# Self-attention output projection recast as row-tiled matmul rounds over four PSUM banks, with its residual adds and store order rescheduled

A Trainium2 kernel in Tile, reviewed for correctness before it was run.

## The reference

~~~python
import numpy as np
import jax
import jax.numpy as jnp
def _softmax(x, axis=-1):
    return jax.nn.softmax(x, axis=axis)
def _gelu(x):
    return jax.nn.gelu(x, approximate=True)
def _silu(x):
    return jax.nn.silu(x)
def _sigmoid(x):
    return jax.nn.sigmoid(x)
def _layernorm(x, axis=-1, eps=1e-05):
    m = jnp.mean(x, axis=axis, keepdims=True)
    v = jnp.var(x, axis=axis, keepdims=True)
    return (x - m) / jnp.sqrt(v + eps)
def _scatter_add(tgt, idx, src, axis=0):
    return tgt.at[idx].add(src)
def _segment_sum(src, seg, n):
    return jax.ops.segment_sum(src, seg, n)
kernel_name = 'mk_xattn_seq_d1_seqx_r4_c0a098'
def setup_inputs(seed: int=0):
    np.random.seed(seed)
    _w = jnp.asarray
    def _rec_inputs():
        import jax
        import jax.numpy as jnp
        _rk = jax.random.key(seed)
        x = 7.22e-05 + 1 * jax.random.normal(jax.random.fold_in(_rk, 1), (2, 1024, 256), jnp.float32)
        _lenS = 1024 - jax.random.randint(jax.random.fold_in(_rk, 7), (2,), 0, max(1, 1024 // 4) + 1, jnp.int32)
        _lenS2 = 154 - jax.random.randint(jax.random.fold_in(_rk, 8), (2,), 0, max(1, 154 // 4) + 1, jnp.int32)
        _ctx_768P = jax.random.normal(jax.random.fold_in(_rk, 11), (2, 16, 192), jnp.float32)
        _ctx_768c = jax.random.dirichlet(jax.random.fold_in(_rk, 511), 0.3 * jnp.ones((16,), jnp.float32), (2, 154))
        _ctx_768t = jnp.einsum('bsk,bkd->bsd', _ctx_768c, _ctx_768P)
        _ctx_768t = _ctx_768t * jax.lax.rsqrt(jnp.mean(jnp.square(_ctx_768t)) + 1e-12) * 0.953939
        ctx_768 = -0.00055796 + 0.999787 * (_ctx_768t + 0.3 * jax.random.normal(jax.random.fold_in(_rk, 611), (2, 154, 192), jnp.float32))
        return (x, ctx_768)
    x, ctx_768 = _rec_inputs()
    def _L0_xattn_setup():
        import jax, jax.numpy as jnp
        import numpy as np
        D_MODEL = 256
        D_COND = 192
        N_HEADS = 16
        D_HEAD = 64
        D_ATTN = N_HEADS * D_HEAD
        D_FF = 4 * D_MODEL
        def _layernorm(x, g, b, eps=1e-05):
            mu = jnp.mean(x, axis=-1, keepdims=True)
            var = jnp.var(x, axis=-1, keepdims=True)
            return (x - mu) * jax.lax.rsqrt(var + eps) * g + b
        def _attention(xq, xkv, wq, wk, wv, wo, bo):
            B, S, _ = xq.shape
            T = xkv.shape[1]
            q = (xq @ wq).reshape(B, S, N_HEADS, D_HEAD)
            k = (xkv @ wk).reshape(B, T, N_HEADS, D_HEAD)
            v = (xkv @ wv).reshape(B, T, N_HEADS, D_HEAD)
            scale = D_HEAD ** (-0.5)
            attn = jnp.einsum('bihd,bjhd->bhij', q, k) * scale
            attn = jax.nn.softmax(attn, axis=-1)
            out = jnp.einsum('bhij,bjhd->bihd', attn, v).reshape(B, S, D_ATTN)
            return out @ wo + bo
        key = jax.random.key(seed)
        ks = jax.random.split(key, 16)
        B, S, T = (8, 256, 64)
        n = jax.random.normal
        inp = {'x': n(ks[0], (B, S, D_MODEL), jnp.float32), 'cond_emb': n(ks[1], (B, T, D_COND), jnp.float32), 'ln1_g': jnp.ones((D_MODEL,), jnp.float32), 'ln1_b': jnp.zeros((D_MODEL,), jnp.float32), 'ln2_g': jnp.ones((D_MODEL,), jnp.float32), 'ln2_b': jnp.zeros((D_MODEL,), jnp.float32), 'ln3_g': jnp.ones((D_MODEL,), jnp.float32), 'ln3_b': jnp.zeros((D_MODEL,), jnp.float32), 'sa_wq': n(ks[2], (D_MODEL, D_ATTN), jnp.float32) * D_MODEL ** (-0.5), 'sa_wk': n(ks[3], (D_MODEL, D_ATTN), jnp.float32) * D_MODEL ** (-0.5), 'sa_wv': n(ks[4], (D_MODEL, D_ATTN), jnp.float32) * D_MODEL ** (-0.5), 'sa_wo': n(ks[5], (D_ATTN, D_MODEL), jnp.float32) * D_ATTN ** (-0.5), 'sa_bo': jnp.zeros((D_MODEL,), jnp.float32), 'ca_wq': n(ks[6], (D_MODEL, D_ATTN), jnp.float32) * D_MODEL ** (-0.5), 'ca_wk': n(ks[7], (D_COND, D_ATTN), jnp.float32) * D_COND ** (-0.5), 'ca_wv': n(ks[8], (D_COND, D_ATTN), jnp.float32) * D_COND ** (-0.5), 'ca_wo': n(ks[9], (D_ATTN, D_MODEL), jnp.float32) * D_ATTN ** (-0.5), 'ca_bo': jnp.zeros((D_MODEL,), jnp.float32), 'ff_w1': n(ks[10], (D_MODEL, 2 * D_FF), jnp.float32) * D_MODEL ** (-0.5), 'ff_b1': jnp.zeros((2 * D_FF,), jnp.float32), 'ff_w2': n(ks[11], (D_FF, D_MODEL), jnp.float32) * D_FF ** (-0.5), 'ff_b2': jnp.zeros((D_MODEL,), jnp.float32)}
        return inp
    _L0_xattn_all = _L0_xattn_setup()
    _L0_xattn_in = {k: v for k, v in _L0_xattn_all.items() if k in ('ln1_g', 'ln1_b', 'ln2_g', 'ln2_b', 'ln3_g', 'ln3_b', 'sa_wq', 'sa_wk', 'sa_wv', 'sa_wo', 'sa_bo', 'ca_wq', 'ca_wk', 'ca_wv', 'ca_wo', 'ca_bo', 'ff_w1', 'ff_b1', 'ff_w2', 'ff_b2')}
    del _L0_xattn_all
    return {'x': x, 'ctx_768': ctx_768, 'L0_xattn_ln1_g': _L0_xattn_in['ln1_g'], 'L0_xattn_ln1_b': _L0_xattn_in['ln1_b'], 'L0_xattn_ln2_g': _L0_xattn_in['ln2_g'], 'L0_xattn_ln2_b': _L0_xattn_in['ln2_b'], 'L0_xattn_ln3_g': _L0_xattn_in['ln3_g'], 'L0_xattn_ln3_b': _L0_xattn_in['ln3_b'], 'L0_xattn_sa_wq': _L0_xattn_in['sa_wq'], 'L0_xattn_sa_wk': _L0_xattn_in['sa_wk'], 'L0_xattn_sa_wv': _L0_xattn_in['sa_wv'], 'L0_xattn_sa_wo': _L0_xattn_in['sa_wo'], 'L0_xattn_sa_bo': _L0_xattn_in['sa_bo'], 'L0_xattn_ca_wq': _L0_xattn_in['ca_wq'], 'L0_xattn_ca_wk': _L0_xattn_in['ca_wk'], 'L0_xattn_ca_wv': _L0_xattn_in['ca_wv'], 'L0_xattn_ca_wo': _L0_xattn_in['ca_wo'], 'L0_xattn_ca_bo': _L0_xattn_in['ca_bo'], 'L0_xattn_ff_w1': _L0_xattn_in['ff_w1'], 'L0_xattn_ff_b1': _L0_xattn_in['ff_b1'], 'L0_xattn_ff_w2': _L0_xattn_in['ff_w2'], 'L0_xattn_ff_b2': _L0_xattn_in['ff_b2']}
def reference(x, ctx_768, L0_xattn_ln1_g, L0_xattn_ln1_b, L0_xattn_ln2_g, L0_xattn_ln2_b, L0_xattn_ln3_g, L0_xattn_ln3_b, L0_xattn_sa_wq, L0_xattn_sa_wk, L0_xattn_sa_wv, L0_xattn_sa_wo, L0_xattn_sa_bo, L0_xattn_ca_wq, L0_xattn_ca_wk, L0_xattn_ca_wv, L0_xattn_ca_wo, L0_xattn_ca_bo, L0_xattn_ff_w1, L0_xattn_ff_b1, L0_xattn_ff_w2, L0_xattn_ff_b2):
    import jax
    import jax.numpy as jnp
    def _L0_xattn_ref(x, cond_emb, ln1_g, ln1_b, ln2_g, ln2_b, ln3_g, ln3_b, sa_wq, sa_wk, sa_wv, sa_wo, sa_bo, ca_wq, ca_wk, ca_wv, ca_wo, ca_bo, ff_w1, ff_b1, ff_w2, ff_b2):
        import jax, jax.numpy as jnp
        import numpy as np
        D_MODEL = 256
        D_COND = 192
        N_HEADS = 16
        D_HEAD = 64
        D_ATTN = N_HEADS * D_HEAD
        D_FF = 4 * D_MODEL
        def _layernorm(x, g, b, eps=1e-05):
            mu = jnp.mean(x, axis=-1, keepdims=True)
            var = jnp.var(x, axis=-1, keepdims=True)
            return (x - mu) * jax.lax.rsqrt(var + eps) * g + b
        def _attention(xq, xkv, wq, wk, wv, wo, bo):
            B, S, _ = xq.shape
            T = xkv.shape[1]
            q = (xq @ wq).reshape(B, S, N_HEADS, D_HEAD)
            k = (xkv @ wk).reshape(B, T, N_HEADS, D_HEAD)
            v = (xkv @ wv).reshape(B, T, N_HEADS, D_HEAD)
            scale = D_HEAD ** (-0.5)
            attn = jnp.einsum('bihd,bjhd->bhij', q, k) * scale
            attn = jax.nn.softmax(attn, axis=-1)
            out = jnp.einsum('bhij,bjhd->bihd', attn, v).reshape(B, S, D_ATTN)
            return out @ wo + bo
        h = _layernorm(x, ln1_g, ln1_b)
        x = _attention(h, h, sa_wq, sa_wk, sa_wv, sa_wo, sa_bo) + x
        h = _layernorm(x, ln2_g, ln2_b)
        x = _attention(h, cond_emb, ca_wq, ca_wk, ca_wv, ca_wo, ca_bo) + x
        h = _layernorm(x, ln3_g, ln3_b)
        p = h @ ff_w1 + ff_b1
        a, gate = (p[..., :D_FF], p[..., D_FF:])
        h = a * jax.nn.gelu(gate, approximate=False) @ ff_w2 + ff_b2
        return h + x
    x = _L0_xattn_ref(x, ctx_768, L0_xattn_ln1_g, L0_xattn_ln1_b, L0_xattn_ln2_g, L0_xattn_ln2_b, L0_xattn_ln3_g, L0_xattn_ln3_b, L0_xattn_sa_wq, L0_xattn_sa_wk, L0_xattn_sa_wv, L0_xattn_sa_wo, L0_xattn_sa_bo, L0_xattn_ca_wq, L0_xattn_ca_wk, L0_xattn_ca_wv, L0_xattn_ca_wo, L0_xattn_ca_bo, L0_xattn_ff_w1, L0_xattn_ff_b1, L0_xattn_ff_w2, L0_xattn_ff_b2)
    return x
_drawn_inputs = setup_inputs
def setup_inputs(seed=0):
    import zlib
    import numpy as np
    out = dict(_drawn_inputs(seed))
    spreads = {'L0_xattn_ln1_g': (1.0, 0.2),
     'L0_xattn_ln1_b': (0.0, 0.1),
     'L0_xattn_ln2_g': (1.0, 0.2),
     'L0_xattn_ln2_b': (0.0, 0.33),
     'L0_xattn_ln3_g': (1.0, 0.2),
     'L0_xattn_ln3_b': (0.0, 0.1),
     'L0_xattn_sa_bo': (0.0, 0.1),
     'L0_xattn_ca_bo': (0.0, 0.1),
     'L0_xattn_ff_b1': (0.0, 0.1),
     'L0_xattn_ff_b2': (0.0, 0.1)}
    factors = {}
    for name, (base, spread) in spreads.items():
        noise = np.random.default_rng([zlib.crc32(name.encode()), seed]).standard_normal(out[name].shape)
        drawn = base * np.exp(spread * noise) if base else spread * noise
        out[name] = jnp.asarray(drawn.astype(out[name].dtype))
    for name, factor in factors.items():
        out[name] = (out[name] * factor).astype(out[name].dtype)
    return out
~~~

## The kernel before

This version passed the check below.

Parts that the change does not touch are left out, as marked.

~~~python
from contextlib import ExitStack
import concourse.bass as bass
import concourse.tile as tile
from concourse import mybir
from concourse.masks import make_identity
from concourse._compat import with_exitstack
F32 = mybir.dt.float32
AF = mybir.ActivationFunctionType
ALU = mybir.AluOpType
AX = mybir.AxisListType
P = 128
EPS = 1e-5
@with_exitstack
def tile_transformer_block(ctx: ExitStack, tc: tile.TileContext, a: dict, out: bass.AP):
    nc = tc.nc
    x, cond = a["x"], a["ctx_768"]
    w = {k[len("L0_xattn_"):]: v for k, v in a.items() if k.startswith("L0_xattn_")}
    B, S, D = x.shape
    T, DC = cond.shape[1:]
    DA = w["sa_wq"].shape[1]
    DF = w["ff_w2"].shape[0]
    DH = 64
    NPAIR = DA // (2 * DH)
    NQ = 4
    HP = NPAIR // NQ
    NT = S // P
    GT = 4
    NG = NT // GT
    NC = D // P
    HR = P // 2
    NH = D // HR
    CC = DC // 2
    KP = T // 2
    KB = 32
    NB = -(-T // KB)
    VC = 2 * P
    HB = 512
    QG = 2 * KB
    TP = NB * KB
    NM = P // QG
    QH = S // 2
    GH = QH // QG
    NK = HB // KB
    TG = HB // T
    NF = DF // P
    SH = GH // 2
    TF = 2
    LAG = SH // 2
    scale = DH ** -0.5
    const = ctx.enter_context(tc.tile_pool(name="const", bufs=1))
    one = ctx.enter_context(tc.tile_pool(name="one", bufs=1))
    wpool = ctx.enter_context(tc.tile_pool(name="w", bufs=1))
    p2 = ctx.enter_context(tc.tile_pool(name="p2", bufs=2))
    small = ctx.enter_context(tc.tile_pool(name="small", bufs=4))
    pt_ = ctx.enter_context(tc.tile_pool(name="pt", bufs=2))
    pp_ = ctx.enter_context(tc.tile_pool(name="pp", bufs=7))
    ps_m = ctx.enter_context(tc.tile_pool(name="ps_m", bufs=2, space=bass.MemoryType.PSUM))
    ps_o = ctx.enter_context(tc.tile_pool(name="ps_o", bufs=2, space=bass.MemoryType.PSUM))
    dram = ctx.enter_context(tc.tile_pool(name="dram", bufs=1, space=bass.MemoryType.DRAM))
    scored = ExitStack()
    ps_s = scored.enter_context(tc.tile_pool(name="ps_s", bufs=2, space=bass.MemoryType.PSUM))
    def mm_tile(name):
        return ps_m.tile([P, HB], F32, tag="mm", name=name)
    def sum_tile(name):
        return ps_o.tile([P, HB], F32, tag="po", name=name)
    xt = {
        (b, g): const.tile([P, GT, D], F32, tag=f"x{b}{g}", name=f"x{b}{g}")
# ... lines 68 to 78 left out
    cols = const.tile([P, n_rows], F32, tag="cols", name="cols")
# ... lines 80 to 86 left out
    rows = pp_.tile([n_rows - n_cols, P], F32, tag="P", name="rows")
# ... lines 88 to 97 left out
    def load_bias(n):
        bias[n] = one.tile([P, D], F32, tag="bias", name=n)
        nc.sync.dma_start(out=bias[n], in_=w[n].partition_broadcast(P))
    def load_rows(pool, tag, name, src, p, queue=nc.sync):
        c = src.shape[0] // p
        t = pool.tile([p, c, src.shape[1]], F32, tag=tag, name=name)
        queue.dma_start(out=t, in_=src.rearrange("(c p) f -> p c f", p=p))
        return t
    def load_slice(name, c0, n, p):
# ... lines 107 to 109 left out
        t = wpool.tile(
# ... lines 111 to 127 left out
    def load_out(kind, b, g):
        t = wo[kind, b, g] = p2.tile([P, HP, D], F32, tag="wo", name=f"{kind}_wo{b}_{g}")
# ... lines 130 to 140 left out
    for b in range(B):
        cn.append(pp_.tile([KP, 2, DC], F32, tag="P", name=f"cn{b}"))
        nc.sync.dma_start(out=cn[b], in_=cond[b].rearrange("(t p) d -> p t d", p=KP))
    load_bias("sa_bo")
    power = const.tile([P, 2], F32, tag="power", name="power")
    nc.gpsimd.memset(power, -0.5)
    ident = const.tile([P, P], F32, tag="ident", name="ident")
    make_identity(nc, ident)
    ctxT = const.tile([CC, 2, B * TP], F32, tag="ctxT", name="ctxT")
    nc.gpsimd.memset(ctxT, 0.0)
    kT = const.tile([P, NPAIR, B * TP], F32, tag="kT", name="kT")
# ... lines 152 to 171 left out
    ends = const.tile([P, DA // 2], F32, tag="ends", name="ends")
# ... lines 173 to 175 left out
    def norm_pieces(kind, b, first=False):
# ... lines 177 to 181 left out
        def stats(t):
            if t == 0:
                st["hT"] = hT[kind, b] = p2.tile(
                    [P, nh, NC * S // nh], F32, tag="hT", name=f"hT_{ln}_{b}")
            if t % 2 == 0:
                st["mv", t] = small.tile([P, 2, 2], F32, tag="mv", name=f"mv_{ln}_{b}_{t}")
            s6 = small.tile([P, 6], F32, tag="st", name=f"st_{ln}_{b}_{t}")
            nc.vector.bn_stats(s6, xt[b, order[t] // GT][:, order[t] % GT, :])
            nc.vector.bn_aggr(st["mv", t // 2 * 2][:, t % 2, :], s6)
        def deviation(t):
            mv = st["mv", t]
            var = small.tile([P, 2], F32, tag="var", name=f"var_{ln}_{b}_{t}")
# ... lines 194 to 196 left out
            rstd = small.tile([P, 2], F32, tag="rstd", name=f"rstd_{ln}_{b}_{t}")
            nc.gpsimd.tensor_tensor(rstd, var, power, ALU.pow)
            st["rstd", t] = rstd
        def normalize(t):
            rstd = st["rstd", t]
            off = small.tile([P, 2], F32, tag="off", name=f"off_{ln}_{b}_{t}")
# ... lines 203 to 206 left out
            xn = pool.tile([P, nh, 2, D // nh], F32, tag=tag, name=f"xn_{ln}_{b}_{t}")
# ... lines 208 to 251 left out
    def add_biases(kind, b):
        bo = {"sa": "sa_bo", "ca": "ca_bo", "ff": "ff_b2"}[kind]
        def add(t):
            xs = xt[b, t // GT][:, t % GT, :]
            nc.gpsimd.tensor_tensor(xs, xs, bias[bo], ALU.add)
# ... lines 257 to 259 left out
    def norm_beside(kind, b):
# ... lines 261 to 268 left out
        for k in range(NT // n + 3):
# ... lines 270 to 275 left out
            if kind == "ca" and b == B - 1 or kind == "ff" and b < B - 1:
                parts = [[f for f in lag[k] if f[1] == turns] for turns in (True, False)]
            for fns in parts:
                if fns:
                    side.append(
                        (any(turns for _, turns in fns), needs, lambda fns=fns: step(fns)))
        if not narrow(kind, b):
            side.append((False, (), lambda: add_biases(kind, b)))
    def two_banks(name):
        return [mm_tile(f"{name}_{r}") for r in range(2)]
    def project_both(pq, wt, h, m, t0=0, n=S // 2, at=0):
        for c in range(NH):
            for f in range(0, P, m):
                for r in range(2):
                    own = slice(r * HR, (r + 1) * HR)
                    nc.tensor.matmul(
                        pq[r][f:f + m, at:at + n], lhsT=wt[own, c, f:f + m],
                        rhs=h[own, c, t0:t0 + n], start=(c == 0), stop=(c == NH - 1),
                        tile_position=(r * HR, f),
                    )
    def take_both(dst, pq, mul=None, t0=0, n=S // 2, shared=False):
        for r in range(2):
            k0, own = r * S // 2 + t0, pq[r][:, :n]
            if mul is not None:
                if shared and r:
                    nc.vector.tensor_scalar(
                        dst[:, k0:k0 + n], own, mul, 1.0, op0=ALU.mult, op1=ALU.mult)
                else:
# ... lines 304 to 307 left out
            if shared and r:
                nc.vector.tensor_copy(dk, own)
            else:
                nc.scalar.copy(dk, own)
    def project_self_values(v, pv, wt, h, i0, n, soon):
        for i in range(i0, i0 + n):
            for c in range(NH):
                for r in range(2):
                    own = slice(r * HR, (r + 1) * HR)
                    nc.tensor.matmul(
                        pv[r][:, i * P:(i + 1) * P], lhsT=h[own, c, i * P:(i + 1) * P],
                        rhs=wt[own, c, :], start=(c == 0), stop=(c == NH - 1),
                        tile_position=(r * HR, 0),
                    )
        def store():
            tiles = [slice(r * GT + i0, r * GT + i0 + n) for r in range(2)]
            for r in range(2):
                nc.scalar.copy(
                    v[:, tiles[r], 0, :],
                    pv[r][:, i0 * P:(i0 + n) * P].rearrange("p (t d) -> p t d", d=P))
            if i0 + n == GT:
                move()
        def other_half():
            nc.sync.dma_start(out=v[:QG, :, 1, :], in_=v[QG:, :, 0, :])
            nc.sync.dma_start(out=v[QG:, :, 1, :], in_=v[:QG, :, 0, :])
        def move():
            if soon:
                other_half()
            else:
                later.append(other_half)
        return store
    def costing(n, fn):
        fn.banks = n
        return fn
    def self_unit(b, pr):
        qk["sa", b, pr] = (
            p2.tile([P, S], F32, tag="QT", name=f"q_sa{b}_{pr}"),
            p2.tile([P, S], F32, tag="KT", name=f"k_sa{b}_{pr}"),
            pt_.tile([P, NT, 2, P], F32, tag="V", name=f"v_sa{b}_{pr}"),
        )
    def self_queries(b, pr, m=KB, t0=0):
        pq = two_banks(f"pq_sa{b}_{pr}")
        project_both(pq, wsl["sa", pr, "q"], hT["sa", b], m, t0, S // 2 - t0)
        return lambda: take_both(qk["sa", b, pr][0], pq, scale, t0, S // 2 - t0)
    def self_pieces(b, pr):
        def q():
            self_unit(b, pr)
            return self_queries(b, pr)
        def k():
            pk = two_banks(f"pk_sa{b}_{pr}")
            project_both(pk, wsl["sa", pr, "k"], hT["sa", b], KB)
            return lambda: take_both(qk["sa", b, pr][1], pk)
        return [costing(2, q), costing(2, k)] + value_pieces(b, pr, 1)
    def value_pieces(b, pr, parts, soon=True):
        n = GT // parts
        return [
            costing(2, lambda i=i: project_self_values(
                qk["sa", b, pr][2], two_banks(f"pv_sa{b}_{pr}_{i}"), wsl["sa", pr, "v"],
                hT["sa", b], i * n, n, soon))
            for i in range(parts)
        ]
    def out_piece(kind, b, g, t):
        o = oT[kind, b, g]
        py = spare["out"](f"py_{kind}{b}_{g}_{t}")
        for e in range(2):
            for i in range(HP):
                nc.tensor.matmul(
                    py[:, e * D:(e + 1) * D], lhsT=o[:, i, (t + e) * P:(t + e + 1) * P],
                    rhs=wo[kind, b, g][:, i, :], start=(i == 0), stop=(i == HP - 1),
                )
        xs = xt[b, t // GT][:, t % GT:t % GT + 2, :].rearrange("p t d -> p (t d)")
        def add():
            nc.vector.tensor_tensor(xs, py, xs, ALU.add)
            added.update((kind, b, g, t + e) for e in range(2))
        add.adds = True
        return add
    def out_order(kind):
        return [t for t in tile_order("ff" if kind == "ca" else "ca") if t % 2 == 0]
    def scores(u, q, k, g):
        sc = ps_s.tile([P, 2, HB], F32, tag="s", name=f"s_{u}")
        for a4 in range(4):
            a2, h = divmod(a4, 2)
            for j in range(2):
                r = slice(j * DH, (j + 1) * DH)
                c = g * QG + a2 * KB
                nc.tensor.matmul(
                    sc[a4 * KB:(a4 + 1) * KB, j, :], lhsT=q[r, c:c + KB],
                    rhs=k[r, h * HB:(h + 1) * HB], start=True, stop=True,
                    tile_position=(j * DH, a4 * KB),
                )
        return sc
    def maxima(sc, st, i):
        nc.vector.tensor_reduce(st[:, 0, 0, i, :], sc, AX.X, ALU.max, negate=True)
    def exponents(u, sc, st, i):
        pr = pp_.tile([P, 2, HB], F32, tag="P", name=f"p_{u}")
        for j in range(2):
            nc.scalar.activation(
                pr[:, j, :], sc[:, j, :], AF.Exp, bias=st[:, 0, 0, i, j:j + 1],
                accum_out=st[:, 0, 1, i, j:j + 1],
            )
        return pr
    def exchange(st, last=False):
        for a4 in range(4):
            o4 = a4 ^ 1
            (nc.scalar if last and a4 % 2 else nc.sync).dma_start(
                out=st[a4 * KB:(a4 + 1) * KB, 1], in_=st[o4 * KB:(o4 + 1) * KB, 0]
            )
    def differences(u, st):
        dd = small.tile([P, 2, 4], F32, tag="dd", name=f"dd_{u}")
# ... lines 417 to 420 left out
    def denominators(u, st, dd):
        ee = small.tile([P, 2, 4], F32, tag="ee", name=f"ee_{u}")
        nc.scalar.activation(ee, dd, AF.Exp)
        zz = small.tile([P, 2, 4], F32, tag="zz", name=f"zz_{u}")
        nc.gpsimd.tensor_tensor(zz, ee, st[:, :, 1].rearrange("p s i j -> p s (i j)"), ALU.mult)
        den = small.tile([P, 4], F32, tag="den", name=f"den_{u}")
        nc.gpsimd.tensor_tensor(den, zz[:, 0, :], zz[:, 1, :], ALU.add)
        return ee, den
    def weigh(po, v, pT, t):
        for e in range(2):
            for a2 in range(2):
                r = slice(a2 * QG, (a2 + 1) * QG)
                n = 2 * t + (e ^ a2)
                for d in range(0, 2 * DH, KB):
                    nc.tensor.matmul(
                        po[a2][d:d + KB, :QH // 2],
                        lhsT=v[r, t, e, d:d + KB], rhs=pT[r, d // DH * NK + n, :],
                        start=(t == 0 and e == 0), stop=(t == NT - 1 and e == 1),
                        tile_position=(a2 * QG, d),
                    )
    work, outs = [], []
    side, lates = [], []
    stores, adds = [], []
    later, soon = [], []
    def run(piece):
        done = piece()
        if done is not None:
            (adds if getattr(done, "adds", False) else stores).append(done)
    def flush(queue):
        for fn in queue:
            fn()
        queue.clear()
    def run_work(n, n_side, bank=None, n_sum=0):
        while n > 0 and work:
            n -= work[0].banks
            run(work.pop(0))
        for _ in range(min(n_side, len(side))):
            needs_bank, needs, fn = side[0]
            if needs_bank and not bank and n <= 0 or not added.issuperset(needs):
                break
            if needs_bank and not bank:
                n -= 1
            spare["bank"] = bank or mm_tile
            run(fn)
            side.pop(0)
        for i in range(min(max(n, 0) + n_sum, len(outs))):
            spare["out"] = mm_tile if i < n else sum_tile
            run(outs.pop(0))
    def out_pieces(kind, b, half, tiles):
        outs.extend(lambda t=t: out_piece(kind, b, half, t) for t in tiles)
    units = [(b, pr) for b in range(B) for pr in range(NPAIR)]
    NU = len(units)
    SA = 2 * SH * NU
    slot, halves = {}, {}
    def reciprocals(p):
        v = slot[p]
        v["rd"] = small.tile([P, 4], F32, tag="rd", name=f"rd_{p}")
        nc.vector.reciprocal(v["rd"], v["den"])
    def weighted(p, i):
        v = slot[p]
# ... lines 481 to 487 left out
    def factors(p):
        v = slot[p]
        v["f"] = small.tile([P, 4], F32, tag="dd", name=f"f_{p}")
        nc.vector.tensor_tensor(v["f"], v["rd"], v["ee"][:, 0, :], ALU.mult)
    def weighted_beside(p, i):
        v = slot[p]
# ... lines 494 to 497 left out
    def turn_group(p, i):
        if p < 0:
            return
        h, g = divmod(p, SH)
        if g == 0 and i == 0:
            halves[h] = pt_.tile([P, 2 * NK, QH // 2], F32, tag="pT", name=f"pT_{h}")
        c = (2 * g + i) * KB
        nc.vector.transpose(
            halves[h][:, :, c:c + KB],
            slot[p]["members"][i].rearrange("p j (n k) -> p (j n) k", k=KB)
# ... lines 508 to 521 left out
            v["ee"], v["den"] = denominators(p, v["st"], v["dd"])
    def self_values(h, part):
        b, pr = units[h // 2]
        if part == 0:
            halves[h, "po"] = [sum_tile(f"po_{h}_{a2}") for a2 in range(2)]
            if pr % HP == 0 and h % 2 == 0:
                oT["sa", b, pr // HP] = pt_.tile([P, HP, S], F32, tag="oT", name=f"o_sa{b}_{pr}")
        po = halves[h, "po"]
        for t in range(NT // 2 * part, NT // 2 * (part + 1)):
            weigh(po, qk["sa", b, pr][2], halves[h], t)
        if part == 0:
            return None
        dst = oT["sa", b, pr // HP][:, pr % HP, (h % 2) * QH:(h % 2 + 1) * QH]
        def store():
            for a2 in range(2):
                nc.scalar.copy(
                    dst.rearrange("p (g a i) -> p g a i", a=2, i=KB)[:, :, a2, :],
                    po[a2][:, :QH // 2].rearrange("p (g i) -> p g i", i=KB),
                )
        return store
    def self_first(p):
        b, pr = units[p // (2 * SH)]
        g = p % (2 * SH)
        q, k, _ = qk["sa", b, pr]
        st = small.tile([P, 2, 2, 2, 2], F32, tag="st8", name=f"st_{p}")
        sc = [scores(f"{p}_{i}", q, k, 2 * g + i) for i in range(2)]
        maxima(sc[0], st, 0)
        if p >= 2:
            reciprocals(p - 2)
        maxima(sc[1], st, 1)
        def then():
            members = [exponents(f"{p}_0", sc[0], st, 0)]
            softmax_steps(p)
            members.append(exponents(f"{p}_1", sc[1], st, 1))
            softmax_join(p - 1)
            exchange(st, p == SA - 1)
            slot[p] = {"st": st, "members": members}
            turn_group(p - 3, 1)
            if p >= 2:
                turn_group(p - 2, 0)
        return then
    held, kept = [], []
    def self_beside(ui):
        nxt = self_pieces(*units[ui + 1]) if ui + 1 < NU else cross_pieces(*units[0])
        if ui + 1 < NU:
            work.extend(nxt)
        else:
            work.extend(nxt[:1])
            held.extend(nxt[1:])
        if ui >= HP:
            ob, og = divmod((ui - HP) // HP, NQ)
            t0 = (ui % HP) * 2
            out_pieces("sa", ob, og, out_order("sa")[t0:t0 + 2])
        if ui == 1:
            norm_beside("sa", 1)
        if ui in (4, 6):
            add_biases("sa", (ui - 4) // 2)
        if ui == NPAIR + 1:
            norm_beside("ca", 0)
    def load_ahead(p):
        ui, n = divmod(p, 2 * SH)
        for what in "qkv":
            at = {"q": 2, "k": 3, "v": 2 * SH - 1}[what] + 3 * (ui == 0 and what != "v")
            if n != at or ui + 2 >= NU and what == "k":
                continue
            if ui + 2 < NU:
                load_weights("sa", units[ui + 2][1], what)
            elif ui + 2 == NU or what == "q":
                load_weights("ca", units[ui + 2 - NU][1], what)
        if p == SA - SH:
            load_weights("ca", units[2][1], "q")
        if n == 2 * SH - 2 and ui % HP == 1 and p < SA - 2:
            k = ui // HP
            load_out("sa", *divmod(k, NQ))
        if p == 3:
            load_keys(3, 3)
        if p == SH + 1:
            load_ends()
        if p == SA - SH - 6:
            load_keys(6, 2)
    CG = [(t, min(TG, NT - t)) for t in range(0, NT, TG)]
    CA = len(CG) * NU
    crossed, pTc = {}, {}
    def cross_queries(b, pr, m=P, bank=mm_tile, tag="QT"):
        q = qk["ca", b, pr] = p2.tile([P, S], F32, tag=tag, name=f"q_ca{b}_{pr}")
        pq = [bank(f"pq_ca{b}_{pr}_{r}") for r in range(2)]
        project_both(pq, wsl["ca", pr, "q"], hT["ca", b], m)
        return lambda: take_both(q, pq, scale)
    def load_keys(pr, n):
        t = load_rows(wpool, "ck", f"ca_wk_{pr}", w["ca_wk"][:, pr * P:(pr + n) * P], CC)
        for i in range(n):
            wsl["ca", pr + i, "k"] = t[:, :, i * P:(i + 1) * P]
    def context_keys(pr, bank):
        pk = bank(f"pk_{pr}")
        for c in range(2):
            nc.tensor.matmul(
                pk[:, :B * TP], lhsT=wsl["ca", pr, "k"][:, c, :], rhs=ctxT[:, c, :],
                start=(c == 0), stop=(c == 1),
            )
        return lambda: nc.scalar.copy(kT[:, pr, :], pk[:, :B * TP])
    def load_ends():
        t = pt_.tile([CC, 2, 2, DA // 2], F32, tag="oT", name="ca_wv_ends")
# ... lines 624 to 627 left out
    vd = {
        (b, pr): dram.tile([TP, VC], F32, name=f"vd{b}_{pr}")
        for b in range(B) for pr in range(0, NPAIR, 2)
    }
    def context_ends():
        pe = mm_tile("pe")
        for c in range(2):
            for b in range(B):
                for half in range(2):
                    r0 = (2 * b + half) * KB
                    nc.tensor.matmul(
                        pe[r0:r0 + KB, :], lhsT=ctxT[:, c, (b + 1) * TP - KB:(b + 1) * TP],
                        rhs=wsl["ends"][:, c, half, :], start=(c == 0), stop=(c == 1),
                        tile_position=(0, r0),
                    )
        def keep(b, pr):
            half, c0 = divmod(pr * P, DA // 2)
            last = (2 * b + half) * KB
            nc.sync.dma_start(out=vd[b, pr][P:, :], in_=ends[last:last + KB, c0:c0 + VC])
        def store():
            nc.scalar.copy(ends, pe)
            later.extend(
                lambda b=b, pr=pr: [keep(b, pr), keep(b, pr + 2)]
                for b in range(B) for pr in range(0, NPAIR, 4))
        return store
    def context_values(b, pr, bank=mm_tile):
        v = vs["ca", b, pr // 2] = pt_.tile([P, NB, VC], F32, tag="V", name=f"v_ca{b}_{pr}")
        pv = bank(f"pv_ca{b}_{pr}")
        for c in range(2):
            nc.tensor.matmul(
                pv[:, :VC], lhsT=ctxT[:, c, b * TP:b * TP + P],
                rhs=wsl["ca", pr, "v"][:, c, :], start=(c == 0), stop=(c == 1),
            )
        def store():
            own = one.tile([P, VC], F32, tag="own_v", name=f"own_v{b}_{pr}")
# ... lines 663 to 677 left out
    def cross_first(c):
        ui, n = divmod(c, len(CG))
        b, pr = units[ui]
        t0, nt = CG[n]
        q, k = qk["ca", b, pr], kT[:, pr, b * TP:b * TP + T]
        sc = ps_s.tile([P, 2, HB], F32, tag="s", name=f"sc_{c}")
# ... lines 684 to 690 left out
        neg = small.tile([P, 2, 4], F32, tag="zz", name=f"neg_{c}")
# ... lines 692 to 695 left out
        def then(between=None):
            pr_ = pp_.tile([P, 2, TG, NB * KB], F32, tag="P", name=f"p_{c}")
            nc.gpsimd.memset(pr_[:, :, :, T:], 0.0)
            den = small.tile([P, 2, TG], F32, tag="den", name=f"den_{c}")
# ... lines 700 to 707 left out
            def late():
                rden = small.tile([P, 2, TG], F32, tag="rden", name=f"rden_{c}")
# ... lines 710 to 729 left out
    def cross_values(ui, banks):
        b, pr = units[ui]
        v, v0 = vs["ca", b, pr // 2], pr % 2 * P
        if pr % HP == 0:
            oT["ca", b, pr // HP] = pt_.tile([P, HP, S], F32, tag="oT", name=f"o_ca{b}_{pr}")
# ... lines 735 to 762 left out
    NPR = B * 2
    BT = S // 4
    FU = NPR * NF
    wsum, wh, ub, psum, pools = {}, {}, {}, {}, {}
    def hold_gated():
        wf = pt_.tile([P, 2 * NK, QH // 2], F32, tag="pT", name="wf").rearrange("p a b -> p (a b)")
# ... lines 769 to 785 left out
    def part_tile(name):
        return pools["f"].tile([P, HB], F32, tag="f", name=name)
    def weight_sums(n):
        if n == 0:
            for i in (1, 2):
                wsum[i] = p2.tile([P, DF], F32, tag="KT", name=f"w1s{i}")
        if n == DF // (2 * P):
            wsum[4] = p2.tile([P, DF], F32, tag="QT", name="w1s4")
# ... lines 794 to 805 left out
    def token_sums(pair):
# ... lines 807 to 809 left out
        t = pp_.tile([P, 3, BT], F32, tag="P", name=f"hs{pair}")
# ... lines 811 to 828 left out
    def gate_first(n):
        pair, f = divmod(n, NF)
        if f == 0:
            one_u = pt_.tile([P, NF, BT], F32, tag="oT" if pair % 2 else "V", name=f"u{pair}_0")
# ... lines 833 to 835 left out
            else:
                other = pt_.tile([P, NF, BT], F32, tag="oT" if pair % 2 else "V", name=f"u{pair}_1")
            ub[pair] = (one_u, other)
        own = pp_.tile([P, 4, BT], F32, tag="P", name=f"own{n}")
# ... lines 840 to 881 left out
    def hold_sums():
        wx = pt_.tile([P, 2 * NK, QH // 2], F32, tag="pT", name="wx").rearrange("p a b -> p (a b)")
        n2 = NF // 2 * BT
        half["t"] = {
            i: wpool.tile([P, NF // 2, P], F32, tag=tag, name=f"w2s{i}", bufs=2 if tag == "wq" else 1)
# ... lines 887 to 905 left out
    def row_sums(pair, c):
        s = {i: own[:, c, :] for i, own in half["s"][pair % 2].items()}
        (a11, a12), (a21, a22) = ([ub[pair][j][:, 2 * c + e, :] for e in range(2)] for j in range(2))
        tt = nc.gpsimd.tensor_tensor
        tt(s[5], a21, a22, ALU.add)
        tt(s[6], s[5], a11, ALU.subtract)
        tt(s[3], a12, s[6], ALU.subtract)
        tt(a21, a11, a21, ALU.subtract)
    def partial(pair, i, m):
        if m == 1:
            bank = mm_tile if pair == NPR - 1 and i else sum_tile
            summed[pair, i] = [bank(f"pf{pair}_{i}_{r}") for r in range(2)]
        into, own = summed[pair, i]
        at = {2: 0, 3: 1, 4: 2, 5: 3}.get(m)
        region = own[:, (m != 1) * P:][:, :P] if at is None else into[:, at * P:(at + 1) * P]
        token = slice(i * P, (i + 1) * P)
        for c in range(NF // 2):
            lhs = {
# ... lines 924 to 927 left out
            rhs = half["t"][m][:, c, :] if rhs is None else quarter(*rhs)[:, c, :]
            nc.tensor.matmul(
                region, lhsT=lhs, rhs=rhs, start=(c == 0 and m != 7), stop=(c == NF // 2 - 1),
                skip_group_check=True)
        if m in (2, 4, 5):
            return None
        b, g = divmod(pair, NG)
        xs = xt[b, g].rearrange("p (j i) (d k) -> p i j d k", i=TF, k=P)[:, i]
        def plus(x, y):
            nc.vector.tensor_tensor(x, y, x, ALU.add)
        def send(j, queue):
            t = 2 * TF * pair % NT + j * TF + i
            queue.dma_start(out=out[b, t * P:(t + 1) * P, :], in_=xt[b, g][:, j * TF + i, :])
        def store():
            if m == 1:
                plus(xs, region.unsqueeze(1).unsqueeze(1).broadcast_to([P, 2, 2, P]))
            elif m == 6:
                plus(xs[:, 0, 1], region)
            elif m == 3:
                plus(xs, into.rearrange("p (j d k) -> p j d k", j=2, d=2))
                plus(xs[:, 0, 1], into[:, 3 * P:4 * P])
                send(0, nc.sync)
            else:
                plus(xs[:, 1], region.unsqueeze(1).broadcast_to([P, 2, P]))
                send(1, nc.scalar if pair == NPR - 1 and i else nc.sync)
        return store
    def sum_slot():
        return partial(*sums.pop(0))
    with tc.manual_schedule():
        stats, deviation, normalize, turn = norm_pieces("sa", 0, True)
        spare["bank"] = sum_tile
        def emit(*pieces):
            for piece in pieces:
                run(piece)
            flush(stores)
        self_unit(*units[0])
        own = [ps_s.tile([P, 2, HB], F32, tag="s", name=f"first_{r}") for r in range(2)]
        banks = {"q": [own[r][:, 0, :] for r in range(2)], "k": [own[r][:, 1, :] for r in range(2)]}
        def part(what, i):
            at = banks[what] if i < 2 else banks["k2"]
            project_both(at, wsl["sa", 0, what], hT["sa", 0], P, i * P, P, i % 2 * P)
        def take(what, i):
            at = banks[what] if i < 2 else banks["k2"]
            take_both(qk["sa", 0, 0]["qk".index(what)], at, scale if what == "q" else None,
                      i * P, 2 * P, shared=True)
        for _ in range(27):
            nc.tensor.transpose(own[0][:, 1, :P], ident, ident)
        emit(stats[0], stats[1], deviation[0])
        emit(stats[2], stats[3], normalize[0], deviation[1], stats[4], normalize[1])
# ... lines 977 to 983 left out
        copies = turn[2]()
        part("q", 1)
        emit(normalize[3])
        copies()
        part("k", 1)
        copies = turn[3]()
        banks["k2"] = two_banks("first_k")
        part("k", 2)
        copies()
        take("q", 0)
        take("k", 0)
        part("k", 3)
        take("k", 2)
        load_keys(0, 3)
        ahead = load_ahead_parts()
        ahead[0] = lambda: load_weights("sa", units[1][1], "k")
        ahead[1] = lambda: load_weights("sa", units[1][1], "q")
        side.append((True, (), lambda: together(*(lambda b=b: turn_context(b) for b in range(B)))))
        side.append((True, (), lambda: context_keys(0, sum_tile)))
        side.append((True, (), lambda: together(*(
            lambda pr=pr: context_keys(pr, sum_tile) for pr in (1, 2)))))
        side.append((True, (), turn_rows))
        work.append(costing(2, lambda: self_queries(*units[0], P, 2 * P)))
        work.extend(value_pieces(*units[0], 2, False))
        for p in range(SA):
            if p % (2 * SH) == 0:
                self_beside(p // (2 * SH))
            if p == SA - SH:
                work.extend(held)
                held.clear()
            then = self_first(p)
            flush(stores)
            then()
            if adds:
                adds.pop(0)()
            flush(kept)
            ui, n = divmod(p, 2 * SH)
            if later and (p < 4 or n in (2, 4, 6) and p < SA - 2):
                later.pop(0)()
            if p in ahead:
                ahead[p]()
            load_ahead(p)
            if p < 2 * SH - 1 or p % SH in (1, 2):
                run_work(2 if p < SA - SH else 1, n > SH or p < SH, sum_tile)
                if p == LAG:
                    load_weights("sa", units[1][1], "v")
                if p == 3 * SH + 2:
                    run(context_ends)
                elif p == SH + 2:
                    run(lambda: together(*(
                        lambda pr=pr: context_keys(pr, sum_tile) for pr in (3, 4))))
                    flush(stores)
                elif p == SA - 2:
                    run(lambda: context_values(*units[0]))
                    for pr in (6, 7):
                        run(lambda: context_keys(pr, sum_tile))
                    flush(stores)
            else:
                if p == SH + 3:
                    kept.append(context_keys(5, mm_tile))
                run(lambda: self_values(p // SH - 1 - (p % SH == 0), int(p % SH == 0)))
        for c in range(CA):
            if c == 0:
                pTc["ring"] = pt_.tile(
                    [P, 2 * NK, QH // 2], F32, tag="pT", name="pT_ca"
                ).rearrange("p a b -> p (a b)")[:, :3 * 2 * NB * NT * KB].rearrange(
                    "p (u n j q) -> p u n j q", u=3, n=NB, j=2)
            if c == SH:
                out_pieces("sa", B - 1, NQ - 1, out_order("sa"))
                w1, w2, parts = hold_gated()
                add_biases("ca", 0)
                others = later[:] + [lambda: None] * (len(parts) - len(later))
                later[:] = [fn for pair in zip(parts, others) for fn in pair] + others[len(parts):]
            ui, n = divmod(c, len(CG))
            nxt = units[ui + 1] if ui + 1 < NU else None
            if n == 0:
                cross_beside(ui)
            elif n == 1 and 1 <= ui < NU - 2:
                load_weights("ca", units[ui + 2][1], "q")
            elif n == 2 and nxt and ui:
                load_weights("ca", nxt[1], "v")
            flush(adds)
            between = None
            if c < 2:
                if c == 0:
                    turn_group(SA - 3, 1)
                reciprocals(SA + c - 2)
                factors(SA + c - 2)
            then = cross_first(c)
            if c < 2:
                weighted(SA + c - 2, 0)
                weighted_beside(SA + c - 2, 1)
                if c == 0:
                    slot[SA - 1]["dd"] = differences(SA - 1, slot[SA - 1]["st"])
                    between = lambda: softmax_join(SA - 1)
            flush(stores)
            flush(lates)
            if n == 0 and ui > 1:
                own, between = cross_values(ui - 2, [mm_tile] * 2 + [sum_tile] * 2)
                lates.append(then(between))
                own()
            else:
                lates.append(then(between))
            if c < 2:
                turn_group(SA + c - 2, 0)
                turn_group(SA + c - 2, 1)
            cross_drain(c)
            if c == 0:
                run(lambda: self_values(2 * NU - 2, 1))
            elif c == 1:
                run(lambda: cross_queries(*units[2]))
            elif c in (2, 3):
                run(lambda: self_values(2 * NU - 1, c - 2))
            elif n == 0:
                run_work(0, 1)
            elif n == 1:
                spare["turned"] = True
                if ui == 1 or not nxt:
                    run_work(2, 0)
# ... lines 1103 to 1105 left out
            else:
                run_work(0, 0, n_sum=1)
                flush(adds)
                if ui and ui % 2 == 0:
                    run(lambda: context_values(*units[ui]))
                run_work(0, 1, mm_tile)
                flush(stores)
                if ui > 1:
                    run_work(0, 0, n_sum=1)
                if ui and ui % HP == 0:
                    load_out("ca", *divmod(ui // HP - 1, NQ))
            if c == 0:
                load_out("sa", B - 1, NQ - 1)
            for _ in range(min(2, len(later))):
                later.pop(0)()
            if c == CA - 16:
                weighted = [fn for n in range(4) for fn in weight_sums(n)]
            if CA - 16 <= c < CA - 4:
                weighted.pop(0)()
            elif c >= CA - 3:
                for n in {CA - 3: (4,), CA - 2: (5, 6), CA - 1: (7,)}[c]:
# ... lines 1127 to 1131 left out
        pools["f"] = ctx.enter_context(
            tc.tile_pool(name="ps_f", bufs=4, space=bass.MemoryType.PSUM))
        flush(adds)
        for k in range(2 * FU):
            c = CA + k
            weighed = {0: [part_tile] * 3 + [sum_tile], 3: [part_tile] * 2 + [sum_tile] * 2}.get(k)
            flush(adds)
            if k == 0:
                for copies in cross_values(NU - 2, weighed):
# ... lines 1141 to 1177 left out
_INS = [
# ... lines 1179 to 1185 left out
def kernel(**inputs):
# ... lines 1187 to 1191 left out
    for name in _INS:
        v = _np.ascontiguousarray(inputs[name])
        arrays[f"in_{name}_dram"] = v
        args[name] = nc.dram_tensor(
# ... lines 1196 to 1198 left out
    out = nc.dram_tensor("out_0_dram", shape, F32, kind="ExternalOutput").ap()
# ... lines 1200 to 1204 left out
~~~

## The change

The self-attention output projection used to run as full-height K=128 matmuls, two token tiles to a bank. It now runs as 64-row by 32-column array tiles, so the two row halves of the array work side by side on different banks. Four token tiles take four banks, and the halves swap banks between rounds so that each bank receives both halves of the contraction. Two residual adds go inside the softmax step and two into the next steps, and the stores before the rounds are reversed so that the banks needed first are freed first.

~~~diff
--- before.py
+++ after.py
@@ -380,8 +380,27 @@
             nc.vector.tensor_tensor(xs, py, xs, ALU.add)
             added.update((kind, b, g, t + e) for e in range(2))
         add.adds = True
         return add
+    def out_rounds(b, g, tiles):
+        o = oT["sa", b, g]
+        py = [bank(f"pr{b}_{g}_{t}") for bank, t in zip([sum_tile] * 2 + [mm_tile] * 2, tiles)]
+        for n, places in enumerate(((0, 1), (2, 3), (1, 0), (3, 2))):
+            for i in range(HP):
+                for f in range(0, P, KB):
+                    for r, at in enumerate(places):
+                        own, t0 = slice(r * HR, (r + 1) * HR), tiles[at] * P + f
+                        nc.tensor.matmul(
+                            py[at][f:f + KB, :D], lhsT=o[own, i, t0:t0 + KB],
+                            rhs=wo["sa", b, g][own, i, :], start=(n < 2 and i == 0),
+                            stop=(n > 1 and i == HP - 1), tile_position=(r * HR, f),
+                            skip_group_check=True)
+        def add(at):
+            t = tiles[at]
+            xs = xt[b, t // GT][:, t % GT, :]
+            nc.vector.tensor_tensor(xs, py[at][:, :D], xs, ALU.add)
+            added.add(("sa", b, g, t))
+        return [lambda at=at: add(at) for at in range(4)]
     def out_order(kind):
         return [t for t in tile_order("ff" if kind == "ca" else "ca") if t % 2 == 0]
     def scores(u, q, k, g):
         sc = ps_s.tile([P, 2, HB], F32, tag="s", name=f"s_{u}")
@@ -548,20 +567,21 @@
         maxima(sc[0], st, 0)
         if p >= 2:
             reciprocals(p - 2)
         maxima(sc[1], st, 1)
-        def then():
+        def then(between):
             members = [exponents(f"{p}_0", sc[0], st, 0)]
             softmax_steps(p)
             members.append(exponents(f"{p}_1", sc[1], st, 1))
             softmax_join(p - 1)
             exchange(st, p == SA - 1)
             slot[p] = {"st": st, "members": members}
             turn_group(p - 3, 1)
+            flush(between)
             if p >= 2:
                 turn_group(p - 2, 0)
         return then
-    held, kept = [], []
+    held, kept, rounds = [], [], []
     def self_beside(ui):
         nxt = self_pieces(*units[ui + 1]) if ui + 1 < NU else cross_pieces(*units[0])
         if ui + 1 < NU:
             work.extend(nxt)
@@ -570,9 +590,9 @@
             held.extend(nxt[1:])
         if ui >= HP:
             ob, og = divmod((ui - HP) // HP, NQ)
             t0 = (ui % HP) * 2
-            out_pieces("sa", ob, og, out_order("sa")[t0:t0 + 2])
+            rounds.append((ob, og, [t + e for t in out_order("sa")[t0:t0 + 2] for e in range(2)]))
         if ui == 1:
             norm_beside("sa", 1)
         if ui in (4, 6):
             add_biases("sa", (ui - 4) // 2)
@@ -1010,22 +1030,28 @@
                 self_beside(p // (2 * SH))
             if p == SA - SH:
                 work.extend(held)
                 held.clear()
+            ui, n = divmod(p, 2 * SH)
             then = self_first(p)
             flush(stores)
-            then()
+            taken = []
+            if rounds and n == (2 if ui == NU - 1 else 2 * SH - 2):
+                taken = out_rounds(*rounds.pop(0))
+            then(taken[:2])
             if adds:
                 adds.pop(0)()
+            adds.extend(taken[2:])
             flush(kept)
-            ui, n = divmod(p, 2 * SH)
             if later and (p < 4 or n in (2, 4, 6) and p < SA - 2):
                 later.pop(0)()
             if p in ahead:
                 ahead[p]()
             load_ahead(p)
             if p < 2 * SH - 1 or p % SH in (1, 2):
                 run_work(2 if p < SA - SH else 1, n > SH or p < SH, sum_tile)
+                if n == SH + 1:
+                    stores.reverse()
                 if p == LAG:
                     load_weights("sa", units[1][1], "v")
                 if p == 3 * SH + 2:
                     run(context_ends)
~~~

## The check

The check is the build for the chip, then a run in the instruction-level simulator with its race detector on. The run must end, and the outputs must be finite and agree with the reference within bounds. The ways it can end:

A. it passes
B. a data race: two accesses to the same memory (SBUF, PSUM or DRAM) that nothing orders, a PSUM bank conflict among them
C. a semaphore race: a wait that different increments can meet, or an increment or clear that is not ordered with a wait and can change what the wait sees
D. deadlock or hang: instructions wait on each other for ever, whether the build finds the cycle, the simulator stops, or the run times out
E. NaN or inf turns up in an output or on the way
F. wrong values: finite, but they differ from the reference by more than the check allows
G. a read of memory that was never written or still holds another tile's data, or an access out of bounds
H. the build refuses the kernel: no space, an operand or instruction that the hardware rules do not allow, or a check of the builder such as low-precision accumulation
I. the chip stops the program with an error

## The review, before the run

Constants: HP=2, SH=4, NU=16, SA=128, NT=8. Let `n` be the step within a unit of 8.

**PSUM slots (largest risk).** `ps_s` holds four banks, `ps_m` two and `ps_o` two, so `out_rounds` takes every bank outside the scores. A holder whose release comes later in PE order would deadlock.
- Sum tiles: `self_values` opens `po` at n=3 and n=7 and finishes at n=4 and the next n=0. Its store is flushed at n=5 and n=1. Rounds run at n=6, or n=2 in unit 15, so never between the two parts.
- A side piece at n=5 may hold sum tiles. Its store runs in `flush(stores)` at n=6, before `out_rounds` is emitted.
- Mm tiles: three two-bank work pieces run at n=1, 2 and 5. The n=5 store is flushed before the rounds, and no work is left at n=6. Side pieces there receive `sum_tile`.
- Release of `py[0]` and `py[1]`: `flush(between)` in the same step, before the n=6 side piece or the n=7 `self_values`.
- Release of `py[2]` and `py[3]`: `adds.pop(0)()` at n=7 and the next n=0, before the next mm request at n=1.
- Unit 15: rounds at n=2, adds at n=3 and n=4. `held` joins `work` at n=4 and first runs at n=5. `work` got only `nxt[:1]`, consumed at n=1.
- The direct mm users, `context_ends` at p=14, `context_keys(5, mm_tile)` at p=7 and `context_values` at p=126, miss all of these windows.

**Accumulation.** Banks 0 and 1 start in round 0, banks 2 and 3 in round 1, at `i == 0` for each quadrant `f`. Each quadrant gets one start, then three accumulating matmuls. `stop` falls on `i == HP - 1` of rounds 2 and 3. By the Trainium skill's "PSUM — Partial Sum Buffer", a start clears only the bank by the quadrants written, so starts at other `f` do no harm. `project_both` already uses this pattern.

**Row-tile collision (least trusted place).** Two row tiles must not write one bank at once. Within a round, r=0 and r=1 name different banks. Bank 1 is written by r=1 in round 0 and by r=0 in round 2, with all 16 matmuls of round 1 between. Those occupy each of the eight array tiles twice, and the skill's "TensorE: Matmul & The Clock Gate" says matmuls start and end in program order. Banks 2 and 3 are likewise separated by round 2. A detector that demanded a semaphore here would object.

**Operands.** `o[own, i, t0:t0+KB]` is [64,32], the right side is [64,256], and the output sits at partitions f..f+31. `tile_position=(r * HR, f)` matches both starts. The two 64-row halves sum to the old 128-row contraction.

**oT and wo lifetimes.** Group og needs units 2og and 2og+1. Its last store is emitted at n=5 of unit 2og+2, one step before first use. Its last read is in unit 2og+3, and a third `oT` generation is written only from unit 2og+5. `load_out` comes at n=6 of unit 2og+1. At unit 2og+5 it reuses a slot last read two units earlier.

**Engine order.** DVE adds wait on the rounds. The rounds wait on stores emitted earlier, and those wait on PE work emitted earlier still. No cycle.

**Host code.** `taken[:2]` is a copy, so `flush` clearing it leaves `taken[2:]` whole. `lambda at=at` binds correctly. `added` gets the same keys, no later than before, so the norm's `needs` are met. The final group (B-1, NQ-1) still uses `out_pieces`.

**`stores.reverse()`.** At n=5 the list holds one work store and at most one side store. They evacuate separate banks to separate tiles. Value halves still move before n=7.

**Numerics.** fp32 throughout; only the summation order changes.

Chances: A 82%, B 7%, C 1%, D 4%, E 0.5%, F 2.5%, G 1%, H 1.5%, I 0.5%.

Forecast: A

## The result

The version failed with a data race.

~~~text
PsumBankConflict: PSUM bank conflict (core 0): PE WRITE(pr0_0_1_2437) and the earlier PE WRITE(pr0_0_1_2437) both use PSUM bank 3, partitions 0-31, and nothing orders them: the earlier instruction is PE instruction #1338 and engine PE is only synchronized with PE instructions through #1312. PSUM collision: two Tensor Engine matmuls from different row tiles (stationary operands at SBUF partitions 64 and 0, tiling mode 64x32) write the same PSUM bank quadrant (partitions 0-31 and 0-31) without ordering. The PE array runs different row tiles of one tiling mode concurrently; on trn2 this is NRT error 1004 (PSUM_COLLISION) at 4 or more fp32 columns per matmul and silently wrong sums at 1-2 columns. Order the two with a semaphore wait, or put them on different banks. (neuron-cc's scheduler fences such pairs, in a pass concourse does not run; Tile serializes the accesses to each PSUM bank.)
Prior Instruction I-2449 :  PE Matmult out=[dt.float32@pr0_0_1_2437_set:[[512, 32], [1, 256]]] in=[dt.float32@sa_wo0_0_1659_set+33024:[[512, 64], [1, 256]], dt.float32@o_sa0_0_929_set+132224:[[2048, 64], [1, 32]]] start_tensor_calc=False stop_tensor_calc=False tile_size=(64, 32) tile_position=(64, 0) 
Current Instruction I-2472 :  PE Matmult out=[dt.float32@pr0_0_1_2437_set:[[512, 32], [1, 256]]] in=[dt.float32@sa_wo0_0_1659_set:[[512, 64], [1, 256]], dt.float32@o_sa0_0_929_set+128:[[2048, 64], [1, 32]]] start_tensor_calc=False stop_tensor_calc=False tile_size=(64, 32) tile_position=(0, 0) 
~~~

## The repair

A later version passed the same check. Against the failing version:

~~~diff
--- before.py
+++ after.py
@@ -378,54 +378,64 @@
         xs = xt[b, t // GT][:, t % GT:t % GT + 2, :].rearrange("p t d -> p (t d)")
         def add():
             nc.vector.tensor_tensor(xs, py, xs, ALU.add)
             added.update((kind, b, g, t + e) for e in range(2))
         add.adds = True
         return add
     def out_rounds(b, g, tiles):
         o = oT["sa", b, g]
         py = [bank(f"pr{b}_{g}_{t}") for bank, t in zip([sum_tile] * 2 + [mm_tile] * 2, tiles)]
-        for n, places in enumerate(((0, 1), (2, 3), (1, 0), (3, 2))):
+        def cross(pair, swapped):
             for i in range(HP):
                 for f in range(0, P, KB):
-                    for r, at in enumerate(places):
+                    for r in (1, 0):
+                        at = 2 * pair + (r ^ swapped)
                         own, t0 = slice(r * HR, (r + 1) * HR), tiles[at] * P + f
                         nc.tensor.matmul(
                             py[at][f:f + KB, :D], lhsT=o[own, i, t0:t0 + KB],
-                            rhs=wo["sa", b, g][own, i, :], start=(n < 2 and i == 0),
-                            stop=(n > 1 and i == HP - 1), tile_position=(r * HR, f),
-                            skip_group_check=True)
+                            rhs=wo["sa", b, g][own, i, :],
+                            start=swapped == 0 and i == 0, stop=swapped == 1 and i == HP - 1,
+                            tile_position=(r * HR, f), skip_group_check=True)
+        def second(pair):
+            seen = small.tile([1, 1], F32, tag="seen", name=f"seen{b}_{g}_{tiles[2 * pair]}", bufs=1)
+            nc.scalar.copy(seen, py[2 * pair][:1, :1])
+            cross(pair, 1)
         def add(at):
             t = tiles[at]
             xs = xt[b, t // GT][:, t % GT, :]
             nc.vector.tensor_tensor(xs, py[at][:, :D], xs, ALU.add)
             added.add(("sa", b, g, t))
-        return [lambda at=at: add(at) for at in range(4)]
+        for pair in range(2):
+            cross(pair, 0)
+        second(0)
+        return [lambda: second(1)], [lambda at=at: add(at) for at in range(4)]
     def out_order(kind):
         return [t for t in tile_order("ff" if kind == "ca" else "ca") if t % 2 == 0]
     def scores(u, q, k, g):
         sc = ps_s.tile([P, 2, HB], F32, tag="s", name=f"s_{u}")
         for a4 in range(4):
             a2, h = divmod(a4, 2)
             for j in range(2):
                 r = slice(j * DH, (j + 1) * DH)
                 c = g * QG + a2 * KB
                 nc.tensor.matmul(
                     sc[a4 * KB:(a4 + 1) * KB, j, :], lhsT=q[r, c:c + KB],
                     rhs=k[r, h * HB:(h + 1) * HB], start=True, stop=True,
                     tile_position=(j * DH, a4 * KB),
                 )
         return sc
     def maxima(sc, st, i):
         nc.vector.tensor_reduce(st[:, 0, 0, i, :], sc, AX.X, ALU.max, negate=True)
-    def exponents(u, sc, st, i):
+    def exponents(u, sc, st, i, between=()):
         pr = pp_.tile([P, 2, HB], F32, tag="P", name=f"p_{u}")
         for j in range(2):
+            for fn in between if j else ():
+                fn()
             nc.scalar.activation(
                 pr[:, j, :], sc[:, j, :], AF.Exp, bias=st[:, 0, 0, i, j:j + 1],
                 accum_out=st[:, 0, 1, i, j:j + 1],
             )
         return pr
     def exchange(st, last=False):
         for a4 in range(4):
             o4 = a4 ^ 1
             (nc.scalar if last and a4 % 2 else nc.sync).dma_start(
@@ -562,27 +572,28 @@
         b, pr = units[p // (2 * SH)]
         g = p % (2 * SH)
         q, k, _ = qk["sa", b, pr]
         st = small.tile([P, 2, 2, 2, 2], F32, tag="st8", name=f"st_{p}")
         sc = [scores(f"{p}_{i}", q, k, 2 * g + i) for i in range(2)]
         maxima(sc[0], st, 0)
         if p >= 2:
             reciprocals(p - 2)
         maxima(sc[1], st, 1)
-        def then(between):
-            members = [exponents(f"{p}_0", sc[0], st, 0)]
+        def then(between, taken):
+            members = [exponents(f"{p}_0", sc[0], st, 0, between)]
             softmax_steps(p)
             members.append(exponents(f"{p}_1", sc[1], st, 1))
             softmax_join(p - 1)
             exchange(st, p == SA - 1)
             slot[p] = {"st": st, "members": members}
             turn_group(p - 3, 1)
-            flush(between)
+            for fn in taken:
+                fn()
             if p >= 2:
                 turn_group(p - 2, 0)
         return then
     held, kept, rounds = [], [], []
     def self_beside(ui):
         nxt = self_pieces(*units[ui + 1]) if ui + 1 < NU else cross_pieces(*units[0])
         if ui + 1 < NU:
             work.extend(nxt)
         else:
@@ -1028,22 +1039,22 @@
         for p in range(SA):
             if p % (2 * SH) == 0:
                 self_beside(p // (2 * SH))
             if p == SA - SH:
                 work.extend(held)
                 held.clear()
             ui, n = divmod(p, 2 * SH)
             then = self_first(p)
             flush(stores)
-            taken = []
+            between, taken = (), ()
             if rounds and n == (2 if ui == NU - 1 else 2 * SH - 2):
-                taken = out_rounds(*rounds.pop(0))
-            then(taken[:2])
+                between, taken = out_rounds(*rounds.pop(0))
+            then(between, taken[:2])
             if adds:
                 adds.pop(0)()
             adds.extend(taken[2:])
             flush(kept)
             if later and (p < 4 or n in (2, 4, 6) and p < SA - 2):
                 later.pop(0)()
             if p in ahead:
                 ahead[p]()
             load_ahead(p)
~~~

## Which parts matter

Each of these was run through the same check:

- only the part of the repair at lines 387 to 390 (from `for n, places in enumerate(((0, 1), (2, 3), (1, 0), (3, 2))):`) of the failing version: was refused by the build ("  line 1227, in kernel: with tile.TileContext(nc) as tc:")
- only the part of the repair at lines 420 to 423 (from `def exponents(u, sc, st, i):`) of the failing version: failed with a data race, as before
- the repair without its part at lines 402 to 402 (from `return [lambda at=at: add(at) for at in range(4)]`) of the failing version: was refused by the build ("ValueError: too many values to unpack (expected 2) /   line 1235, in kernel: tile_transformer_block(tc, args, out) /   line 1047, in tile_transformer_block: between, taken = out_rounds(*rounds.pop(0))")

## Why

`out_rounds` writes each PSUM bank from both row halves of the array, and nothing but the PE queue stands between the two halves. The lines are `for n, places in enumerate(((0, 1), (2, 3), (1, 0), (3, 2))):` and `for r, at in enumerate(places):`. In round 0, `r=1` writes `py[1]`; in round 2, `r=0` writes `py[1]`. The first reader of any `py` is an `add`, which is emitted after all four rounds. No other engine touches a bank between its two row tiles, so nothing makes the PE wait there for the earlier row tile's matmuls.

The message's operands match. The earlier matmul reads `o` at 132224 = 64·2048 + 1024 + 128, which is row half 1, `i=1`, token tile 1, `f=0`. Its `wo` offset is 33024 = 64·512 + 256, again row half 1 and `i=1`. The later one reads `o` at 128 and `wo` at 0, which is row half 0, `i=0`, token tile 1, `f=0`.

A round holds 2·4·2 = 16 matmuls. The earlier one has index 8+1 = 9 in its round. The later one is the first matmul two rounds on, at distance 32−9 = 23, and I-2472 minus I-2449 is 23. The same count would fit `at=3` in rounds 1 and 3, but round 2 comes first, so `at=1` is the likelier reading.

Both write partitions 0-31 of one bank. The detector has the PE synchronized with itself only through #1312, before the earlier matmul #1338, so the pair counts as unordered.

In the repair, the ordering comes from `second`: `nc.scalar.copy(seen, py[2 * pair][:1, :1])` followed by `cross(pair, 1)`. The copy reads a bank the first pass wrote, so ScalarE waits for the PE. The swapped pass writes that bank again, so the PE waits for ScalarE.

The loop `for r in (1, 0)` fits this. In the first pass the last matmul is `r=0` into `py[2 * pair]`, the copied bank. In the swapped pass the first matmul is `r=1` into that same bank. One copy therefore covers both banks of the pair, given that dependencies are kept per bank, as the message says of Tile. By this reading it is a real wait on completed matmuls, so it cures the fault and does not merely quiet the detector.

The hook `between` in `exponents`, the new signature of `then` and the handling of `taken` only place the second pair's copy and matmuls between two exponentials, and the adds after them. Adding the hook in `exponents` alone failed with the same race, so it is not the cure.

The part at lines 387 to 390 alone was refused by the build. Read from the diff, it defines `cross` without calling it, so `py` is never written. The tool text shown gives no cause, so that is an inference.

The repair without its part at line 402 is refused with `too many values to unpack`. That is a mismatch of return values; the replacement of line 402 also holds the calls to `cross` and `second`.

`stores.reverse()` is unchanged in the version that passed. It is not involved.

No run removes only the `seen` copy or only the `(1, 0)` order. That the copy supplies the ordering, and that the loop order is needed with it, rests on the message and the dependency reading. Another repair could keep one row tile per bank and sum the two partial banks with a second add (not run).

## On a chip

The Trainium skill's "PSUM — Partial Sum Buffer" reports that TensorE writes from different row tiles of one tiling mode into one bank × quadrant raise error 1004 at 4 or more fp32 columns, and these matmuls write 256, so an overlap would do harm. It leaves the ordering to software. Nothing shown settles whether the 22 matmuls between this pair keep the two from overlapping on a chip.

## The review in hindsight

The review found the place, called it "least trusted place", and still chose A, with 7% on B. The step that went wrong starts from a true count, "Bank 1 is written by r=1 in round 0 and by r=0 in round 2, with all 16 matmuls of round 1 between." The review took distance in the PE queue, together with in-order start and end, as the ordering the check requires. It then wrote "A detector that demanded a semaphore here would object" and did not follow that up, although the check runs with its race detector on.

The code could have settled it. Between the two writers of `py[1]` no engine reads `py`, because the `add` functions are returned after the last round. No semaphore wait on the round-0 matmuls can arise there.

The printed code also shows no such swap before the change. `project_both` writes `pq[r]`, `scores` writes `sc[..., j, :]` and `weigh` writes `po[a2]`, and in each of them the row tile and the bank share one index. "`project_both` already uses this pattern" holds for the start flags per quadrant, but it gives no precedent for two row tiles in one bank.

## What to carry to other kernels

When matmuls are split into row tiles, list for each PSUM bank and 32-partition quadrant which row tiles write it, whatever the columns or the accumulation group. If there is more than one in the same tiling mode, look for a semaphore wait or an explicit drain between them. Matmuls of another round in between did not count as ordering for the check. Keeping one row tile per bank leaves no such pair. The passing version put another engine's read of the bank between the passes, with the last matmul of the first pass and the first of the next on the bank that is read; when doing the same, check that the read waits for that last matmul and that the PE waits for the read.
